# A change to a kernel

A Trainium2 kernel in raw Bass. Each change is traced through the code before it is run; then its result is given, and at the end why.

## The inputs

From the reference program:

~~~python
kernel_name = 'mk_xattn_seq_d2_seqx_r4_d86a6b'
~~~

The reference program's inputs, by name, type and shape:

~~~text
x: float32 [16, 512, 256]
ctx_1024: float32 [16, 64, 256]
itok_BxS_0_255: int32 [16, 512]
L0_xattn_gamma_q: float32 [256]
L0_xattn_gamma_kv: float32 [256]
L0_xattn_Wq: float32 [256, 256]
L0_xattn_Wk: float32 [256, 256]
L0_xattn_Wv: float32 [256, 256]
L0_xattn_Wo: float32 [256, 256]
L1_xattn_Wq: float32 [256, 256]
L1_xattn_bq: float32 [256]
L1_xattn_Wk: float32 [256, 256]
L1_xattn_bk: float32 [256]
L1_xattn_Wv: float32 [256, 256]
L1_xattn_bv: float32 [256]
L1_xattn_Wf: float32 [256, 256]
L1_xattn_bf: float32 [256]
L1_xattn_ln_gamma: float32 [256]
L1_xattn_ln_beta: float32 [256]
~~~

## The kernel

This version passes the check below. Parts that the changes do not touch are left out, as marked.

~~~python
import concourse.bass as bass
from concourse import mybir
from contextlib import ExitStack
B, T, D, K, H = 16, 512, 256, 64, 16
HD = D // H
P = 128
DC = D // P
TT = T // P
PAIRS = H // 2
HPH = H // DC
EPS_RMS = 1.1920929e-07
EPS_DEN = 1e-06
LN_EPS = 1e-05
CT = B * K // P
RING = 4
C_ID, C_HEAD, C_HALF, C_DEN, C_POS, C_END = 0, 128, 136, 138, 234, 236
def xattn_pair(nc: bass.Bass, xT, ctx, ctxT, idx, gq, gkv, wq0T, wk0T, wv0T, wo0T,
               wq1, bq1, wk1, bk1, wv1, bv1, wf1, bf1, ln_g, ln_b, consts, out):
    f32 = mybir.dt.float32
    f32r = mybir.dt.float32r
    i32 = mybir.dt.int32
    ALU = mybir.AluOpType
    ACT = mybir.ActivationFunctionType
    AX = mybir.AxisListType
    es = ExitStack()
    with es:
        def sb(name, shape, dt=f32):
            return es.enter_context(nc.sbuf_tensor(name, shape, dt))
        def sem(name):
            return es.enter_context(nc.semaphore(name))
        cst = sb("cst", [P, C_END])
        ident = cst[:, C_ID:C_ID + P]
        head_mask = cst[:, C_HEAD:C_HEAD + HPH]
        half_mask = cst[:, C_HALF:C_HALF + 2]
        den_sel = cst[:, C_DEN:C_DEN + 96].rearrange("p (s c) -> p s c", s=3)
# ... lines 36 to 44 left out
        x_ring = sb("x_ring", [P, RING, DC, T])
# ... lines 46 to 49 left out
        w_hi = {n: sb("wh_" + n, [P, DC, D], f32r) for n in ("q0", "o0", "q1")}
        w_lo = {n: sb("wl_" + n, [P, DC, D], f32r) for n in ("q0", "o0", "q1")}
        k0_hi = sb("k0_hi", [P, DC, B * K], f32r)
        k0_lo = sb("k0_lo", [P, DC, B * K], f32r)
        kb_hi = sb("kb_hi", [P, DC, HPH * K], f32r)
        kb_lo = sb("kb_lo", [P, DC, HPH * K], f32r)
# ... lines 56 to 60 left out
        x_hi = sb("x_hi", [P, DC, T], f32r)
        x_lo = sb("x_lo", [P, DC, T], f32r)
        q0_hi = sb("q0_hi", [P, DC, T], f32r)
        q0_lo = sb("q0_lo", [P, DC, T], f32r)
        w = sb("w", [P, PAIRS, T])
        den_sb = sb("den_sb", [P, T])
# ... lines 67 to 69 left out
        o_hi = sb("o_hi", [P, DC, T], f32r)
        o_lo = sb("o_lo", [P, DC, T], f32r)
        xp_hi = sb("xp_hi", [P, DC, T], f32r)
        xp_lo = sb("xp_lo", [P, DC, T], f32r)
# ... lines 74 to 88 left out
        xsq, rep_sb, oT, _, xpT, q1T, _, _ = (bufs[:, n, :].rearrange("p (c t) -> p c t", c=DC) for n in range(8))
# ... lines 90 to 102 left out
        ps = es.enter_context(nc.psum_tensor("ps", [P, 8, 512], f32))
# ... lines 104 to 111 left out
        above_ready, mask_ready, xsq_ready, xh_ready, xl_ready = map(sem, (
            "above_ready", "mask_ready", "xsq_ready", "xh_ready", "xl_ready"))
        q0_mm, q0h_ready, q0l_ready, s_mm, relu_done, w_ready = map(sem, (
            "q0_mm", "q0h_ready", "q0l_ready", "s_mm", "relu_done", "w_ready"))
        den_mm, num_mm, den_cp, denT_mm, dmin_ready, dcl_ready, rden_ready = map(sem, (
            "den_mm", "num_mm", "den_cp", "denT_mm", "dmin_ready", "dcl_ready", "rden_ready"))
        rexp_ready, rep_mm, rep_cp, o_ready, oh_ready, ol_ready = map(sem, (
            "rexp_ready", "rep_mm", "rep_cp", "o_ready", "oh_ready", "ol_ready"))
        xp_mm, xp_ready, xph_ready, xpl_ready, q1_mm, q1_ready, sc_mm = map(sem, (
            "xp_mm", "xp_ready", "xph_ready", "xpl_ready", "q1_mm", "q1_ready", "sc_mm"))
        smax_ready, sdiff_ready, ex_ready, ssum_ready, rsum_ready, enf_ready, enh_ready, en_ready = map(sem, (
            "smax_ready", "sdiff_ready", "ex_ready", "ssum_ready", "rsum_ready", "enf_ready", "enh_ready", "en_ready"))
        eT_mm, eT_ready, z_mm = map(sem, ("eT_mm", "eT_ready", "z_mm"))
# ... lines 125 to 128 left out
        FIRST_STEADY, LAST_STEADY = 2, B - 1
        def steps(engine, step):
            step(0, None, None)
            step(1, 0, None)
            with engine.Fori(FIRST_STEADY, LAST_STEADY) as i:
                step(i, i - 1, i - 2)
            step(B - 1, B - 2, B - 3, last=True)
            step(None, B - 1, B - 2)
            step(None, None, B - 1)
        def first(n):
            return isinstance(n, int) and n == 0
        def f32_view(t):
            return t.bitcast(f32)
        RESULTS = ["act"] * 4 + ["act"] * 4 + ["dve"] * 4 + ["act"] * CT + ["dve"] * CT
        K1, V1, K0, V0, VF = 0, 4, 8, 12, 12 + CT
        def copied_until(n, engine):
            return sum(e == engine for e in RESULTS[:n + 1])
        @block.sync
        def _(sp):
            def weight(name, src, done):
                sp.dma_start(raw[name], src.rearrange("(c p) e -> p c e", p=P)).then_inc(done, 16)
            def load(i):
                sp.dma_start(x_ring[:, i % RING, :, :], xT[i].rearrange("(c p) t -> p c t", p=P)).then_inc(x_in, 16)
                sp.dma_start(idx_ring[:, i % RING, :], idx[i].partition_broadcast(P)).then_inc(idx_in, 16)
            for i, v in enumerate((gq, gkv, bq1, bk1, bv1)):
                sp.dma_start(vec[:, i, :], v).then_inc(consts_in, 16)
            sp.dma_start(cst[:, :], consts).then_inc(consts_in, 16)
            weight("k1", wk1, wk1_in)
            sp.dma_start(ctxT_sb, ctxT.rearrange("(c p) n -> p c n", p=P)).then_inc(ctxT_in, 16)
            sp.dma_start(ctx_sb, ctx.rearrange("(t p) d -> p t d", p=P)).then_inc(ctx_in, 16)
            weight("v1", wv1, wv1_in)
            weight("k0", wk0T, w0_in)
# ... lines 161 to 166 left out
            for t, v in ((bf_row, bf1), (lng_row, ln_g), (lnb_row, ln_b)):
                sp.dma_start(t[:, :], v.partition_broadcast(P)).then_inc(w1_in, 16)
            sp.wait_ge(prep_act, copied_until(VF - 1, "act"))
            for half in range(2):
                for odd in range(2):
                    sp.dma_start(v0d[half * K:(half + 1) * K, odd::2, :], v0n[odd * K:(odd + 1) * K, :, :]).then_inc(v0d_in, 16)
            sp.wait_ge(x_in, 16)
            sp.wait_ge(idx_in, 16)
            load(1)
            sp.wait_ge(prep_dve, copied_until(VF + CT - 1, "dve"))
            sp.wait_ge(weights_ready, 3)
            for half in range(2):
                for odd in range(2):
                    sp.dma_start(vfd[half * K:(half + 1) * K, odd::2, :], vfn[odd * K:(odd + 1) * K, :, :]).then_inc(vfd_in, 16)
            for i in range(2, RING):
                sp.wait_ge(x_in, 16 * i)
                sp.wait_ge(idx_in, 16 * i)
                load(i)
            with sp.Fori(1, B - RING + 1) as read:
                sp.wait_ge(mask_ready, read)
                sp.wait_ge(xp_ready, read)
                sp.wait_ge(x_in, 16 * read + 16 * (RING - 1))
                sp.wait_ge(idx_in, 16 * read + 16 * (RING - 1))
                load(read + (RING - 1))
        @block.gpsimd
        def _(pool):
            G = nc.gpsimd
# ... lines 194 to 196 left out
            G.memset(k1T[:, :, B * K:], 0.0).then_inc(k1_padded, 1)
            pool.wait_ge(cms_done, CT)
            G.tensor_scalar(cmean[:, :], cms[:, :], 1.0 / D, EPS_RMS, ALU.mult, ALU.add).then_inc(cmean_done, 1)
            pool.wait_ge(cmean_done, 1)
            pool.wait_ge(half_set, 3)
            G.tensor_tensor(crs[:, :], cmean[:, :], minus_half[:, :], ALU.pow).then_inc(crs_done, 1)
            def build_kblk(f):
                for table, blk in ((k0_hi, kb_hi), (k0_lo, kb_lo)):
                    for g in range(DC):
                        i = G.tensor_tensor(blk[:, g, :].rearrange("p (h k) -> p h k", k=K),
                                            f32_view(table[:, g, bass.ts(f, K)]).unsqueeze(1).broadcast_to([P, HPH, K]),
                                            head_mask.unsqueeze(2).broadcast_to([P, HPH, K]), ALU.mult)
                i.then_inc(kblk_ready, 1)
            def build_vblk(f):
                G.tensor_tensor(vblk[:, :, :].rearrange("p c (j d) -> p c j d", j=2),
                                v0d[:, f, :].rearrange("p (c j d) -> p c j d", j=2, d=HD),
                                half_mask.unsqueeze(1).unsqueeze(3).broadcast_to([P, PAIRS, 2, HD]),
                                ALU.mult).then_inc(vblk_ready, 1)
            def split_x_lo(f):
                pool.wait_ge(xh_ready, f + 1)
                G.tensor_tensor(x_lo[:, :, :], x_ring[:, f % RING, :, :], f32_view(x_hi[:, :, :]), ALU.subtract).then_inc(xl_ready, 1)
            pool.wait_ge(consts_in, 16 * 6)
            split_x_lo(0)
            pool.wait_ge(prep_dve, copied_until(V0 - 1, "dve"))
            build_kblk(0)
            pool.wait_ge(v0d_in, 16 * 4)
            build_vblk(0)
            def step(f, b, n, last=False):
                if n is not None:
                    pool.wait_ge(var_ready, n + 1)
                    G.tensor_tensor(veps[:, :], var[:, :], ln_eps[:, :], ALU.add).then_inc(veps_ready, 1)
                    pool.wait_ge(veps_ready, n + 1)
                    G.tensor_tensor(rstd[:, :], veps[:, :], minus_half[:, 0:TT], ALU.pow).then_inc(rstd_ready, 1)
                    pool.wait_ge(rstd_ready, n + 1)
                    pool.wait_ge(nmean_ready, n + 1)
                    G.tensor_tensor(nbias[:, :], nmean[:, :], rstd[:, :], ALU.mult).then_inc(nbias_ready, 1)
                if f is not None and not last:
                    split_x_lo(f + 1)
                if n is not None:
                    pool.wait_ge(zn_ready, n + 1)
                    if not first(n):
                        pool.wait_ge(out_done, 16 * n)
                    G.tensor_tensor(zo, zn, lng_row[:, :].unsqueeze(1).broadcast_to([P, TT, D]), ALU.mult).then_inc(zg_ready, 1)
                    pool.wait_ge(zg_ready, n + 1)
                    G.tensor_tensor(zo, zo, lnb_row[:, :].unsqueeze(1).broadcast_to([P, TT, D]), ALU.add).then_inc(zo_ready, 1)
                    pool.wait_ge(zo_ready, n + 1)
                    pool.dma_start(out[n].rearrange("(j p) d -> p j d", p=P), zo).then_inc(out_done, 16)
                if f is not None and not last:
                    pool.wait_ge(s_mm, 4 * f + 4)
                    build_kblk(f + 1)
                    pool.wait_ge(num_mm, f + 1)
                    build_vblk(f + 1)
                if f is not None:
                    if b is not None:
                        pool.wait_ge(z_mm, b + 1)
                    else:
                        pool.wait_ge(vfd_in, 16 * 4)
                    G.tensor_tensor(vf_hi[:, :], vfd[:, f, :], zeros[:, :], ALU.add).then_inc(vfh_ready, 1)
            steps(pool, step)
            pool.wait_ge(out_done, 16 * B)
        @block.tensor
        def _(pe):
            mm = nc.tensor.matmul
            def result(n, parts):
                if n >= 4:
                    owner = RESULTS[n - 4]
                    pe.wait_ge(prep_act if owner == "act" else prep_dve, copied_until(n - 4, owner))
                for i, (stationary, moving, cols) in enumerate(parts):
                    last = mm(ps[:, 4 + n % 4, 0:cols], stationary, moving, start=(i == 0), stop=(i == len(parts) - 1))
                last.then_inc(prep_mm, 1)
            def transposed(n0, name, src):
                for e in range(DC):
                    for n in range(2):
                        result(n0 + 2 * e + n, [(raw[name][:, c, e * P:(e + 1) * P], src[:, c, n * 512:(n + 1) * 512], 512)
                                                for c in range(DC)])
# ... lines 272 to 277 left out
            for t in range(CT):
# ... lines 279 to 281 left out
                for c in range(DC):
                    last = nc.tensor.transpose(ps[:, t % 4, c * P:(c + 1) * P], kn[:, t, c * P:(c + 1) * P], ident)
                last.then_inc(knT_mm, 1)
            pe.wait_ge(knT_cp, CT)
            pe.wait_ge(folded, 3)
# ... lines 287 to 289 left out
            pe.wait_ge(w1_in, 16 * 6)
            pe.wait_ge(prep_act, copied_until(K0 - 1, "act"))
            for t in range(CT):
                result(VF + t, [(v1T[:, c, t * P:(t + 1) * P], raw["f1"][:, c, :], D) for c in range(DC)])
            pe.wait_ge(prep_dve, copied_until(VF + CT - 1, "dve"))
            pe.wait_ge(weights_ready, 3)
            pe.wait_ge(k1_padded, 1)
            def split_product(o, hi, lo, m_hi, m_lo, chunks):
                for n, c in enumerate(chunks):
                    mm(o, hi(c), m_hi(c), start=(n == 0), stop=False)
                    mm(o, hi(c), m_lo(c), start=False, stop=False)
                    last = mm(o, lo(c), m_hi(c), start=False, stop=(n == len(chunks) - 1))
                return last
            def project(bank0, name, m_hi, m_lo, done):
                for e in range(DC):
                    last = split_product(ps[:, bank0 + e, :],
                                         lambda c: w_hi[name][:, c, e * P:(e + 1) * P],
                                         lambda c: w_lo[name][:, c, e * P:(e + 1) * P],
                                         lambda c: m_hi[:, c, :], lambda c: m_lo[:, c, :], range(DC))
                last.then_inc(done, 1)
            def scores(f, b, pairs):
                for c in pairs:
                    if c == 2 and b is not None:
                        pe.wait_ge(xp_ready, b + 1)
                    if c >= 4 and c % 2 == 0:
                        pe.wait_ge(relu_done, 4 * f + (c - 4) // 2 + 1)
                    cols = slice((c % 4) * P, (c % 4 + 1) * P)
                    last = split_product(ps[:, c % 4, :], lambda g: kb_hi[:, g, cols], lambda g: kb_lo[:, g, cols],
                                         lambda g: q0_hi[:, g, :], lambda g: q0_lo[:, g, :], [c // 4])
                    if c % 2:
                        last.then_inc(s_mm, 1)
            def step(f, b, n, last=False):
                if f is not None:
                    pe.wait_ge(xh_ready, f + 1)
                    pe.wait_ge(xl_ready, f + 1)
                    project(0, "q0", x_hi, x_lo, q0_mm)
                if b is not None:
                    pe.wait_ge(oh_ready, 2 * b + 2)
                    pe.wait_ge(ol_ready, 2 * b + 2)
                    project(2, "o0", o_hi, o_lo, xp_mm)
                if f is not None:
                    pe.wait_ge(q0h_ready, f + 1)
                    pe.wait_ge(q0l_ready, f + 1)
                    pe.wait_ge(kblk_ready, f + 1)
                    scores(f, b, range(0, 4))
                    scores(f, b, range(4, PAIRS))
                if b is not None:
                    pe.wait_ge(xph_ready, b + 1)
                    pe.wait_ge(xpl_ready, b + 1)
                    if not first(b):
                        pe.wait_ge(zn_ready, b)
                    project(6, "q1", xp_hi, xp_lo, q1_mm)
                def numerators(g):
                    for q in range(4):
                        i = mm(ps[32 * q:32 * q + 32, 4 + g, :], vblk[:, 4 * g + q, :], w[:, 4 * g + q, :],
                               start=True, stop=True)
                    return i
                def denominators(g):
                    for q in range(4):
                        i = mm(ps[32 * q:32 * q + 32, 6, :], den_sel[:, g, :], w[:, 4 * g + q, :],
                               start=(g == 0), stop=(g == DC - 1 and q > 0))
                    return i
                if f is not None:
                    pe.wait_ge(vblk_ready, f + 1)
                    if b is not None:
                        pe.wait_ge(o_ready, 2 * b + 2)
                    pe.wait_ge(w_ready, 4 * f + 2)
                    numerators(0)
                if b is not None:
                    pe.wait_ge(q1_ready, b + 1)
                if f is not None:
                    denominators(0)
                if b is not None:
                    for j in range(TT):
                        for c in range(DC):
                            i = mm(ps[:, 7, j * P:(j + 1) * P], q1T[:, c, j * P:(j + 1) * P],
                                   k1T[:, c, bass.ds(b * K, 2 * K)], start=(c == 0), stop=(c == DC - 1))
                    i.then_inc(sc_mm, 1)
                if f is not None:
                    pe.wait_ge(w_ready, 4 * f + 4)
                    denominators(1)
                    pe.wait_ge(xsq_ready, f + 1)
                    for c in range(DC):
                        i = mm(ps[0:32, 6, :], den_sel[:, 2, :], xsq[:, c, :], start=False, stop=(c == DC - 1))
                    i.then_inc(den_mm, 1)
                    numerators(1).then_inc(num_mm, 1)
                    pe.wait_ge(den_cp, f + 1)
                    for j in range(TT):
                        i = nc.tensor.transpose(ps[:, 6, j * P:(j + 1) * P], den_sb[:, j * P:(j + 1) * P], ident)
                    i.then_inc(denT_mm, 1)
                if b is not None:
                    pe.wait_ge(en_ready, b + 1)
                    for j in range(TT):
                        i = nc.tensor.transpose(ps[:, 7, j * P:(j + 1) * P],
                                                f32_view(en[:, j, :, :]).rearrange("p a k -> p (a k)"), ident)
                    i.then_inc(eT_mm, 1)
                    if f is not None:
                        pe.wait_ge(dcl_ready, f + 1)
                    for j in range(TT):
                        if j == 2:
                            pe.wait_ge(eT_ready, b + 1)
                        for c in range(DC):
                            at = (j % 2) * D + c * P
                            mm(ps[:, 6 + j // 2, at:at + P], xpT[:, c, j * P:(j + 1) * P], ident,
                               is_transpose=True, start=(at == 0), stop=False, skip_group_check=True)
                if f is not None:
                    pe.wait_ge(rexp_ready, f + 1)
                    for g in range(DC):
                        for j in range(TT):
                            i = nc.tensor.transpose(ps[:, 2 + g, j * P:(j + 1) * P], rexp[:, j, g * P:(g + 1) * P], ident)
                        i.then_inc(rep_mm, 1)
                if b is not None:
# ... lines 402 to 410 left out
        def _(act):
            A = nc.scalar.activation
            act.wait_ge(consts_in, 16 * 6)
            act.wait_ge(ctx_in, 16)
            for t in range(CT):
                if t:
                    act.wait_ge(cms_done, t)
                A(csq, ctx_sb[:, t, :], ACT.Square, accum_out=cms[:, t:t + 1]).then_inc(cms_done, 1)
            def copy_out(n, dst, cols, func, **kw):
                act.wait_ge(prep_mm, n + 1)
                return A(dst, ps[:, 4 + n % 4, 0:cols], func, **kw)
            for n0, dst, bias in ((K1, k1T, 3), (V1, v1T, 4)):
# ... lines 423 to 426 left out
            for t in range(CT):
                act.wait_ge(knT_mm, t + 1)
                A(knT[:, :, t * P:(t + 1) * P], ps[:, t % 4, 0:D].rearrange("p (c n) -> p c n", c=DC), ACT.Copy).then_inc(knT_cp, 1)
            for e in range(DC):
                for h in range(2):
                    copy_out(K0 + 2 * e + h, k0_hi[:, e, h * 512:(h + 1) * 512], 512, ACT.Copy).then_inc(k0h_cp, 1)
            for t in range(CT):
                copy_out(V0 + t, v0n[:, t, :], D, ACT.Copy).then_inc(prep_act, 1)
            def split_x_hi(f):
                act.wait_ge(x_in, 16 * f + 16)
                if not first(f):
                    act.wait_ge(q0_mm, f)
                A(x_hi[:, :, :], x_ring[:, f % RING, :, :], ACT.Copy).then_inc(xh_ready, 1)
            def square(f, k):
                act.wait_ge(relu_done, 4 * f + k + 1)
                A(w[:, 2 * k:2 * k + 2, :], w[:, 2 * k:2 * k + 2, :], ACT.Square).then_inc(w_ready, 1)
            split_x_hi(0)
            def step(f, b, n, last=False):
                if f is not None:
                    act.wait_ge(q0_mm, f + 1)
                    A(q0_hi[:, :, :], ps[:, 0:2, :], ACT.Copy).then_inc(q0h_ready, 1)
                    if not last:
                        split_x_hi(f + 1)
                    if not first(f):
                        act.wait_ge(den_mm, f)
                    A(xsq, x_ring[:, f % RING, :, :], ACT.Square).then_inc(xsq_ready, 1)
                if n is not None:
                    act.wait_ge(z_mm, n + 1)
                    act.wait_ge(nbias_ready, n + 1)
                    if not first(n):
                        act.wait_ge(zg_ready, n)
                    for j in range(TT):
                        i = A(zn[:, j, :], ps[:, 6 + j // 2, (j % 2) * D:(j % 2 + 1) * D], ACT.Identity,
                              bias=nbias[:, j:j + 1], scale=rstd[:, j:j + 1])
                    i.then_inc(zn_ready, 1)
                if b is not None:
                    act.wait_ge(xp_ready, b + 1)
                    A(xp_hi[:, :, :], xpT, ACT.Copy).then_inc(xph_ready, 1)
                if f is not None:
                    for k in range(4):
                        square(f, k)
                if b is not None:
                    act.wait_ge(q1_mm, b + 1)
                    for e in range(DC):
                        i = A(q1T[:, e, :], ps[:, 6 + e, :], ACT.Gelu, bias=vec[:, 2, e:e + 1])
                    i.then_inc(q1_ready, 1)
                    act.wait_ge(sdiff_ready, b + 1)
                    A(ex[:, :, :], sdiff[:, :, :], ACT.Exp).then_inc(ex_ready, 1)
                if f is not None:
                    act.wait_ge(den_mm, f + 1)
                    A(den_sb[:, :], ps[:, 6, :], ACT.Copy).then_inc(den_cp, 1)
                if b is not None:
                    act.wait_ge(eT_mm, b + 1)
                    A(eT[:, :], ps[:, 7, :], ACT.Copy).then_inc(eT_ready, 1)
                if f is not None:
                    for g in range(DC):
                        act.wait_ge(rep_mm, 2 * f + g + 1)
                        A(rep_sb[:, g, :], ps[:, 2 + g, :], ACT.Copy).then_inc(rep_cp, 1)
                    for g in range(DC):
                        act.wait_ge(o_ready, 2 * f + g + 1)
                        A(o_hi[:, g, :], oT[:, g, :], ACT.Copy).then_inc(oh_ready, 1)
            steps(act, step)
        @block.vector
        def _(dve):
            V = nc.vector
            dve.wait_ge(consts_in, 16 * 6)
            dve.wait_ge(w0_in, 16 * 3)
            for n, g in (("k0", 1), ("v0", 1), ("q0", 0)):
                for c in range(DC):
                    last = V.tensor_scalar(raw[n][:, c, :], raw[n][:, c, :], vec[:, g, c:c + 1], None, ALU.mult)
                last.then_inc(folded, 1)
            dve.wait_ge(crs_done, 1)
            for t in range(CT):
# ... lines 500 to 502 left out
            for i, n in enumerate(("q0", "o0", "q1")):
                V.tensor_copy(w_hi[n][:, :, :], raw[n]).then_inc(weights_hi, 1)
                dve.wait_ge(weights_hi, i + 1)
                V.tensor_tensor(w_lo[n][:, :, :], raw[n], f32_view(w_hi[n][:, :, :]), ALU.subtract).then_inc(weights_ready, 1)
            for e in range(DC):
                for h in range(2):
                    dve.wait_ge(k0h_cp, 2 * e + h + 1)
                    V.tensor_tensor(k0_lo[:, e, h * 512:(h + 1) * 512], ps[:, 4 + (K0 + 2 * e + h) % 4, :],
                                    f32_view(k0_hi[:, e, h * 512:(h + 1) * 512]), ALU.subtract).then_inc(prep_dve, 1)
            for t in range(CT):
                dve.wait_ge(prep_mm, VF + t + 1)
                V.tensor_tensor(vfn[:, t, :], ps[:, 4 + (VF + t) % 4, 0:D], bf_row[:, :], ALU.add).then_inc(prep_dve, 1)
            def build_mask(f):
                dve.wait_ge(idx_in, 16 * f + 16)
                V.tensor_scalar(above[:, :], idx_ring[:, f % RING, :], pos, -1.0, ALU.subtract, ALU.is_ge).then_inc(above_ready, 1)
                dve.wait_ge(above_ready, f + 1)
                V.scalar_tensor_tensor(mask[:, :], idx_ring[:, f % RING, :], pos1, above[:, :], ALU.is_le, ALU.mult).then_inc(mask_ready, 1)
            build_mask(0)
            def relu_mask(f, k):
                dve.wait_ge(s_mm, 4 * f + k + 1)
                V.scalar_tensor_tensor(w[:, 2 * k:2 * k + 2, :], ps[:, 2 * (k % 2):2 * (k % 2) + 2, :], 0.0,
                                       mask[:, :].unsqueeze(1).broadcast_to([P, 2, T]), ALU.max, ALU.mult).then_inc(relu_done, 1)
            def step(f, b, n, last=False):
                if f is not None:
                    dve.wait_ge(q0h_ready, f + 1)
                    V.tensor_tensor(q0_lo[:, :, :], ps[:, 0:2, :], f32_view(q0_hi[:, :, :]), ALU.subtract).then_inc(q0l_ready, 1)
                if b is not None:
                    dve.wait_ge(xp_mm, b + 1)
                    V.tensor_tensor(xpT, ps[:, 2:4, :], x_ring[:, b % RING, :, :], ALU.add).then_inc(xp_ready, 1)
                if f is not None:
                    dve.wait_ge(mask_ready, f + 1)
                    if not first(f):
                        dve.wait_ge(num_mm, f)
                    relu_mask(f, 0)
                    relu_mask(f, 1)
                if b is not None:
                    dve.wait_ge(vfh_ready, b + 1)
                    V.tensor_tensor(vf_lo[:, :], vfd[:, b, :], f32_view(vf_hi[:, :]), ALU.subtract).then_inc(vf_ready, 1)
                    dve.wait_ge(xph_ready, b + 1)
                    V.tensor_tensor(xp_lo[:, :, :], xpT, f32_view(xp_hi[:, :, :]), ALU.subtract).then_inc(xpl_ready, 1)
                if f is not None:
                    relu_mask(f, 2)
                    relu_mask(f, 3)
                    if not last:
                        build_mask(f + 1)
                if b is not None:
                    dve.wait_ge(sc_mm, b + 1)
                    sc = ps[:, 7, :].rearrange("p (j n) -> p j n", n=P)[:, :, 0:K]
                    def per_row(t):
                        return t[:, :].unsqueeze(2).broadcast_to([P, TT, K])
                    V.tensor_reduce(smax[:, :], sc, AX.X, ALU.max).then_inc(smax_ready, 1)
                    dve.wait_ge(smax_ready, b + 1)
                    V.tensor_tensor(sdiff[:, :, :], sc, per_row(smax), ALU.subtract).then_inc(sdiff_ready, 1)
                    dve.wait_ge(ex_ready, b + 1)
                    V.tensor_reduce(ssum[:, :], ex[:, :, :], AX.X, ALU.add).then_inc(ssum_ready, 1)
                    dve.wait_ge(ssum_ready, b + 1)
                    V.reciprocal(rsum[:, :], ssum[:, :]).then_inc(rsum_ready, 1)
                    dve.wait_ge(rsum_ready, b + 1)
                    V.tensor_tensor(enf[:, :, :], ex[:, :, :], per_row(rsum), ALU.mult).then_inc(enf_ready, 1)
                    dve.wait_ge(enf_ready, b + 1)
                    V.tensor_copy(en[:, :, 0, :], enf[:, :, :]).then_inc(enh_ready, 1)
                    dve.wait_ge(enh_ready, b + 1)
                    V.tensor_tensor(en[:, :, 1, :], enf[:, :, :], f32_view(en[:, :, 0, :]), ALU.subtract).then_inc(en_ready, 1)
                if f is not None:
                    dve.wait_ge(denT_mm, f + 1)
                    dT = ps[:, 6, :].rearrange("p (j q r) -> p j q r", j=TT, q=4)
                    V.tensor_scalar(dmin[:, :], dT[:, :, 0, 4], 16.0 * EPS_DEN / D, 16.0 * EPS_DEN * EPS_RMS,
                                    ALU.mult, ALU.add).then_inc(dmin_ready, 1)
                    dve.wait_ge(dmin_ready, f + 1)
                    for g in range(DC):
                        i = V.tensor_tensor(dcl[:, :, HPH * g:HPH * (g + 1)].rearrange("p j (q i) -> p j q i", i=2),
                                            dT[:, :, :, 2 * g:2 * g + 2],
                                            dmin[:, :].unsqueeze(2).unsqueeze(3).broadcast_to([P, TT, 4, 2]), ALU.max)
                    i.then_inc(dcl_ready, 1)
                    dve.wait_ge(dcl_ready, f + 1)
                    V.reciprocal(rden[:, :, :], dcl[:, :, :]).then_inc(rden_ready, 1)
                    dve.wait_ge(rden_ready, f + 1)
# ... lines 580 to 585 left out
                    for g in range(DC):
                        dve.wait_ge(oh_ready, 2 * f + g + 1)
                        V.tensor_tensor(o_lo[:, g, :], oT[:, g, :], f32_view(o_hi[:, g, :]), ALU.subtract).then_inc(ol_ready, 1)
                if b is not None:
                    dve.wait_ge(z_mm, b + 1)
# ... lines 591 to 595 left out
                    V.tensor_tensor(mean_gap[:, :], mean_e, mean_o, ALU.subtract)
                    V.scalar_tensor_tensor(nmean2[:, :], mean_e, -1.0, mean_o, ALU.mult, ALU.subtract)
                    V.tensor_tensor(m2_sum[:, :], m2_e, m2_o, ALU.add).then_inc(parts_ready, 1)
                    dve.wait_ge(parts_ready, b + 1)
                    V.scalar_tensor_tensor(gap_sq[:, :], mean_gap[:, :], 0.25, mean_gap[:, :], ALU.mult, ALU.mult).then_inc(gap_ready, 1)
                    V.tensor_scalar(nmean[:, :], nmean2[:, :], 0.5, None, ALU.mult).then_inc(nmean_ready, 1)
                    dve.wait_ge(gap_ready, b + 1)
                    V.scalar_tensor_tensor(var[:, :], m2_sum[:, :], 1.0 / D, gap_sq[:, :], ALU.mult, ALU.add).then_inc(var_ready, 1)
            steps(dve, step)
def shape_constants():
    import numpy as np
    c = np.zeros((P, C_END), np.float32)
    r = np.arange(P)
    c[r, C_ID + r] = 1.0
    c[r, C_HEAD + r // HD] = 1.0
    c[r, C_HALF + r // K] = 1.0
    for s in range(2):
        c[r, C_DEN + 32 * s + 2 * s + r // K] = 1.0
    c[:, C_DEN + 64 + 4] = 1.0
    c[:, C_POS] = r % K
    c[:, C_POS + 1] = r % K + 1
    return c
def kernel(**inputs):
# ... lines 619 to 622 left out
    def by_partition(v):
        return np.ascontiguousarray(v.reshape(DC, P).T)
# ... lines 625 to 638 left out
    args = [nc.dram_tensor(k, v.shape, mybir.dt.from_np(v.dtype), kind="ExternalInput").ap() for k, v in arrays.items()]
    args.append(nc.dram_tensor("out", (B, T, D), mybir.dt.float32, kind="ExternalOutput").ap())
# ... lines 641 to 644 left out
~~~

## The check

Each version is built for the chip and then run in the instruction-level simulator with its race detector on. The run must end, and the outputs must be finite and agree with the reference within bounds. A version can fail by a data race, a semaphore race, a deadlock, NaN or inf, wrong values, a read of memory that it has not written, or a refusal by the build. The simulator fills memory that was never written with NaN and refuses most reads of bytes that still belong to an earlier tile. The race detector takes semaphore waits and drains, with what follows from them, as order. Queue order serves between TensorE's matmuls and transposes, except in the row-tile case below; on another engine it does not order a compute instruction's write after an earlier compute instruction's read, whatever the distance. It also counts as data races, when nothing orders them, two engines on one PSUM bank and 32-partition quadrant, reads included; two matmuls from different row tiles of one tiling mode into one bank and quadrant; and two Pool instructions in which different Q7 cores both read or both write the same 16 partitions, the cores being counted from each operand's start partition. A wait on an engine's compute instruction covers its earlier compute instructions. Most reads of SBUF or PSUM bytes last written under another tensor's name are refused, padding included.

## Change 1, to the kernel above

~~~diff
--- before.py
+++ after.py
@@ -135,6 +135,18 @@
             step(B - 1, B - 2, B - 3, last=True)
             step(None, B - 1, B - 2)
             step(None, None, B - 1)
+        def steps_turned(engine, head, tail):
+            head(0, None)
+            tail(0, None)
+            head(1, 0)
+            tail(1, 0)
+            head(FIRST_STEADY, FIRST_STEADY - 1)
+            with engine.Fori(FIRST_STEADY, LAST_STEADY) as i:
+                tail(i, i - 1)
+                head(i + 1, i)
+            tail(B - 1, B - 2, last=True)
+            head(None, B - 1)
+            tail(None, B - 1)
         def first(n):
             return isinstance(n, int) and n == 0
         def f32_view(t):
@@ -184,7 +196,7 @@
                 load(i)
             with sp.Fori(1, B - RING + 1) as read:
                 sp.wait_ge(mask_ready, read)
-                sp.wait_ge(xp_ready, read)
+                sp.wait_ge(xp_ready, 2 * read)
                 sp.wait_ge(x_in, 16 * read + 16 * (RING - 1))
                 sp.wait_ge(idx_in, 16 * read + 16 * (RING - 1))
                 load(read + (RING - 1))
@@ -213,8 +225,8 @@
                                 half_mask.unsqueeze(1).unsqueeze(3).broadcast_to([P, PAIRS, 2, HD]),
                                 ALU.mult).then_inc(vblk_ready, 1)
             def split_x_lo(f):
-                pool.wait_ge(xh_ready, f + 1)
-                G.tensor_tensor(x_lo[:, :, :], x_ring[:, f % RING, :, :], f32_view(x_hi[:, :, :]), ALU.subtract).then_inc(xl_ready, 1)
+                pool.wait_ge(xh_ready, 2 * f + 2)
+                G.tensor_tensor(x_lo[:, :, :], x_ring[:, f % RING, :, :], f32_view(x_hi[:, :, :]), ALU.subtract).then_inc(xl_ready, 2)
             pool.wait_ge(consts_in, 16 * 6)
             split_x_lo(0)
             pool.wait_ge(prep_dve, copied_until(V0 - 1, "dve"))
@@ -294,51 +306,46 @@
             pe.wait_ge(prep_dve, copied_until(VF + CT - 1, "dve"))
             pe.wait_ge(weights_ready, 3)
             pe.wait_ge(k1_padded, 1)
-            def split_product(o, hi, lo, m_hi, m_lo, chunks):
-                for n, c in enumerate(chunks):
-                    mm(o, hi(c), m_hi(c), start=(n == 0), stop=False)
-                    mm(o, hi(c), m_lo(c), start=False, stop=False)
-                    last = mm(o, lo(c), m_hi(c), start=False, stop=(n == len(chunks) - 1))
-                return last
-            def project(bank0, name, m_hi, m_lo, done):
-                for e in range(DC):
-                    last = split_product(ps[:, bank0 + e, :],
-                                         lambda c: w_hi[name][:, c, e * P:(e + 1) * P],
-                                         lambda c: w_lo[name][:, c, e * P:(e + 1) * P],
-                                         lambda c: m_hi[:, c, :], lambda c: m_lo[:, c, :], range(DC))
-                last.then_inc(done, 1)
+            def project(bank0, name, m_hi, m_lo, ready_hi, ready_lo, i, done):
+                for c in range(DC):
+                    pe.wait_ge(ready_hi, 2 * i + c + 1)
+                    pe.wait_ge(ready_lo, 2 * i + c + 1)
+                    for e in range(DC):
+                        o = ps[:, bank0 + e, :]
+                        hi, lo = (t[name][:, c, e * P:(e + 1) * P] for t in (w_hi, w_lo))
+                        mm(o, hi, m_hi[:, c, :], start=(c == 0), stop=False)
+                        mm(o, lo, m_hi[:, c, :], start=False, stop=False)
+                        last = mm(o, hi, m_lo[:, c, :], start=False, stop=(c == DC - 1))
+                        if c == DC - 1:
+                            last.then_inc(done, 1)
             def scores(f, b, pairs):
                 for c in pairs:
+                    if c == 0 or c == HPH // 2:
+                        pe.wait_ge(q0h_ready, 2 * f + c // 4 + 1)
+                        pe.wait_ge(q0l_ready, 2 * f + c // 4 + 1)
                     if c == 2 and b is not None:
-                        pe.wait_ge(xp_ready, b + 1)
+                        pe.wait_ge(xp_ready, 2 * b + 2)
                     if c >= 4 and c % 2 == 0:
                         pe.wait_ge(relu_done, 4 * f + (c - 4) // 2 + 1)
                     cols = slice((c % 4) * P, (c % 4 + 1) * P)
-                    last = split_product(ps[:, c % 4, :], lambda g: kb_hi[:, g, cols], lambda g: kb_lo[:, g, cols],
-                                         lambda g: q0_hi[:, g, :], lambda g: q0_lo[:, g, :], [c // 4])
+                    o, g = ps[:, c % 4, :], c // 4
+                    mm(o, kb_hi[:, g, cols], q0_hi[:, g, :], start=True, stop=False)
+                    mm(o, kb_lo[:, g, cols], q0_hi[:, g, :], start=False, stop=False)
+                    last = mm(o, kb_hi[:, g, cols], q0_lo[:, g, :], start=False, stop=True)
                     if c % 2:
                         last.then_inc(s_mm, 1)
             def step(f, b, n, last=False):
                 if f is not None:
-                    pe.wait_ge(xh_ready, f + 1)
-                    pe.wait_ge(xl_ready, f + 1)
-                    project(0, "q0", x_hi, x_lo, q0_mm)
-                if b is not None:
-                    pe.wait_ge(oh_ready, 2 * b + 2)
-                    pe.wait_ge(ol_ready, 2 * b + 2)
-                    project(2, "o0", o_hi, o_lo, xp_mm)
-                if f is not None:
-                    pe.wait_ge(q0h_ready, f + 1)
-                    pe.wait_ge(q0l_ready, f + 1)
+                    project(0, "q0", x_hi, x_lo, xh_ready, xl_ready, f, q0_mm)
+                if b is not None:
+                    project(2, "o0", o_hi, o_lo, oh_ready, ol_ready, b, xp_mm)
+                if f is not None:
                     pe.wait_ge(kblk_ready, f + 1)
-                    scores(f, b, range(0, 4))
-                    scores(f, b, range(4, PAIRS))
-                if b is not None:
-                    pe.wait_ge(xph_ready, b + 1)
-                    pe.wait_ge(xpl_ready, b + 1)
+                    scores(f, b, range(PAIRS))
+                if b is not None:
                     if not first(b):
                         pe.wait_ge(zn_ready, b)
-                    project(6, "q1", xp_hi, xp_lo, q1_mm)
+                    project(6, "q1", xp_hi, xp_lo, xph_ready, xpl_ready, b, q1_mm)
                 def numerators(g):
                     for q in range(4):
                         i = mm(ps[32 * q:32 * q + 32, 4 + g, :], vblk[:, 4 * g + q, :], w[:, 4 * g + q, :],
@@ -346,7 +353,7 @@
                     return i
                 def denominators(g):
                     for q in range(4):
-                        i = mm(ps[32 * q:32 * q + 32, 6, :], den_sel[:, g, :], w[:, 4 * g + q, :],
+                        i = mm(ps[32 * q:32 * q + 32, 0, :], den_sel[:, g, :], w[:, 4 * g + q, :],
                                start=(g == 0), stop=(g == DC - 1 and q > 0))
                     return i
                 if f is not None:
@@ -355,11 +362,10 @@
                         pe.wait_ge(o_ready, 2 * b + 2)
                     pe.wait_ge(w_ready, 4 * f + 2)
                     numerators(0)
+                    pe.wait_ge(relu_done, 4 * f + 3)
+                    denominators(0)
                 if b is not None:
                     pe.wait_ge(q1_ready, b + 1)
-                if f is not None:
-                    denominators(0)
-                if b is not None:
                     for j in range(TT):
                         for c in range(DC):
                             i = mm(ps[:, 7, j * P:(j + 1) * P], q1T[:, c, j * P:(j + 1) * P],
@@ -370,28 +376,29 @@
                     denominators(1)
                     pe.wait_ge(xsq_ready, f + 1)
                     for c in range(DC):
-                        i = mm(ps[0:32, 6, :], den_sel[:, 2, :], xsq[:, c, :], start=False, stop=(c == DC - 1))
+                        i = mm(ps[0:32, 0, :], den_sel[:, 2, :], xsq[:, c, :], start=False, stop=(c == DC - 1))
                     i.then_inc(den_mm, 1)
                     numerators(1).then_inc(num_mm, 1)
                     pe.wait_ge(den_cp, f + 1)
                     for j in range(TT):
-                        i = nc.tensor.transpose(ps[:, 6, j * P:(j + 1) * P], den_sb[:, j * P:(j + 1) * P], ident)
+                        i = nc.tensor.transpose(ps[:, 0, j * P:(j + 1) * P], den_sb[:, j * P:(j + 1) * P], ident)
                     i.then_inc(denT_mm, 1)
-                if b is not None:
+                def back(j):
+                    for c in range(DC):
+                        at = (j % 2) * D + c * P
+                        mm(ps[:, 6 + j // 2, at:at + P], xpT[:, c, j * P:(j + 1) * P], ident,
+                           is_transpose=True, start=(at == 0), stop=False, skip_group_check=True)
+                if b is not None:
+                    back(0)
+                    back(1)
                     pe.wait_ge(en_ready, b + 1)
                     for j in range(TT):
                         i = nc.tensor.transpose(ps[:, 7, j * P:(j + 1) * P],
                                                 f32_view(en[:, j, :, :]).rearrange("p a k -> p (a k)"), ident)
                     i.then_inc(eT_mm, 1)
-                    if f is not None:
-                        pe.wait_ge(dcl_ready, f + 1)
-                    for j in range(TT):
-                        if j == 2:
-                            pe.wait_ge(eT_ready, b + 1)
-                        for c in range(DC):
-                            at = (j % 2) * D + c * P
-                            mm(ps[:, 6 + j // 2, at:at + P], xpT[:, c, j * P:(j + 1) * P], ident,
-                               is_transpose=True, start=(at == 0), stop=False, skip_group_check=True)
+                    pe.wait_ge(eT_ready, b + 1)
+                    back(2)
+                    back(3)
                 if f is not None:
                     pe.wait_ge(rexp_ready, f + 1)
                     for g in range(DC):
@@ -435,16 +442,17 @@
             def split_x_hi(f):
                 act.wait_ge(x_in, 16 * f + 16)
                 if not first(f):
-                    act.wait_ge(q0_mm, f)
-                A(x_hi[:, :, :], x_ring[:, f % RING, :, :], ACT.Copy).then_inc(xh_ready, 1)
+                    act.wait_ge(q0_mm, 2 * f)
+                A(x_hi[:, :, :], x_ring[:, f % RING, :, :], ACT.Copy).then_inc(xh_ready, 2)
             def square(f, k):
                 act.wait_ge(relu_done, 4 * f + k + 1)
                 A(w[:, 2 * k:2 * k + 2, :], w[:, 2 * k:2 * k + 2, :], ACT.Square).then_inc(w_ready, 1)
             split_x_hi(0)
             def step(f, b, n, last=False):
                 if f is not None:
-                    act.wait_ge(q0_mm, f + 1)
-                    A(q0_hi[:, :, :], ps[:, 0:2, :], ACT.Copy).then_inc(q0h_ready, 1)
+                    for g in range(DC):
+                        act.wait_ge(q0_mm, 2 * f + g + 1)
+                        A(q0_hi[:, g, :], ps[:, g, :], ACT.Copy).then_inc(q0h_ready, 1)
                     if not last:
                         split_x_hi(f + 1)
                     if not first(f):
@@ -460,21 +468,26 @@
                               bias=nbias[:, j:j + 1], scale=rstd[:, j:j + 1])
                     i.then_inc(zn_ready, 1)
                 if b is not None:
-                    act.wait_ge(xp_ready, b + 1)
-                    A(xp_hi[:, :, :], xpT, ACT.Copy).then_inc(xph_ready, 1)
-                if f is not None:
-                    for k in range(4):
-                        square(f, k)
-                if b is not None:
-                    act.wait_ge(q1_mm, b + 1)
+                    for g in range(DC):
+                        act.wait_ge(xp_ready, 2 * b + g + 1)
+                        A(xp_hi[:, g, :], xpT[:, g, :], ACT.Copy).then_inc(xph_ready, 1)
+                if f is not None:
+                    square(f, 0)
+                    square(f, 1)
+                if b is not None:
                     for e in range(DC):
+                        act.wait_ge(q1_mm, 2 * b + e + 1)
                         i = A(q1T[:, e, :], ps[:, 6 + e, :], ACT.Gelu, bias=vec[:, 2, e:e + 1])
                     i.then_inc(q1_ready, 1)
+                if f is not None:
+                    square(f, 2)
+                    square(f, 3)
+                if b is not None:
                     act.wait_ge(sdiff_ready, b + 1)
                     A(ex[:, :, :], sdiff[:, :, :], ACT.Exp).then_inc(ex_ready, 1)
                 if f is not None:
                     act.wait_ge(den_mm, f + 1)
-                    A(den_sb[:, :], ps[:, 6, :], ACT.Copy).then_inc(den_cp, 1)
+                    A(den_sb[:, :], ps[:, 0, :], ACT.Copy).then_inc(den_cp, 1)
                 if b is not None:
                     act.wait_ge(eT_mm, b + 1)
                     A(eT[:, :], ps[:, 7, :], ACT.Copy).then_inc(eT_ready, 1)
@@ -522,13 +535,15 @@
                 dve.wait_ge(s_mm, 4 * f + k + 1)
                 V.scalar_tensor_tensor(w[:, 2 * k:2 * k + 2, :], ps[:, 2 * (k % 2):2 * (k % 2) + 2, :], 0.0,
                                        mask[:, :].unsqueeze(1).broadcast_to([P, 2, T]), ALU.max, ALU.mult).then_inc(relu_done, 1)
-            def step(f, b, n, last=False):
-                if f is not None:
-                    dve.wait_ge(q0h_ready, f + 1)
-                    V.tensor_tensor(q0_lo[:, :, :], ps[:, 0:2, :], f32_view(q0_hi[:, :, :]), ALU.subtract).then_inc(q0l_ready, 1)
-                if b is not None:
-                    dve.wait_ge(xp_mm, b + 1)
-                    V.tensor_tensor(xpT, ps[:, 2:4, :], x_ring[:, b % RING, :, :], ALU.add).then_inc(xp_ready, 1)
+            def head(f, b):
+                if f is not None:
+                    for g in range(DC):
+                        dve.wait_ge(q0h_ready, 2 * f + g + 1)
+                        V.tensor_tensor(q0_lo[:, g, :], ps[:, g, :], f32_view(q0_hi[:, g, :]), ALU.subtract).then_inc(q0l_ready, 1)
+                if b is not None:
+                    for g in range(DC):
+                        dve.wait_ge(xp_mm, 2 * b + g + 1)
+                        V.tensor_tensor(xpT[:, g, :], ps[:, 2 + g, :], x_ring[:, b % RING, g, :], ALU.add).then_inc(xp_ready, 1)
                 if f is not None:
                     dve.wait_ge(mask_ready, f + 1)
                     if not first(f):
@@ -538,13 +553,15 @@
                 if b is not None:
                     dve.wait_ge(vfh_ready, b + 1)
                     V.tensor_tensor(vf_lo[:, :], vfd[:, b, :], f32_view(vf_hi[:, :]), ALU.subtract).then_inc(vf_ready, 1)
-                    dve.wait_ge(xph_ready, b + 1)
-                    V.tensor_tensor(xp_lo[:, :, :], xpT, f32_view(xp_hi[:, :, :]), ALU.subtract).then_inc(xpl_ready, 1)
+                    for g in range(DC):
+                        dve.wait_ge(xph_ready, 2 * b + g + 1)
+                        V.tensor_tensor(xp_lo[:, g, :], xpT[:, g, :], f32_view(xp_hi[:, g, :]), ALU.subtract).then_inc(xpl_ready, 1)
                 if f is not None:
                     relu_mask(f, 2)
                     relu_mask(f, 3)
-                    if not last:
-                        build_mask(f + 1)
+            def tail(f, b, last=False):
+                if f is not None and not last:
+                    build_mask(f + 1)
                 if b is not None:
                     dve.wait_ge(sc_mm, b + 1)
                     sc = ps[:, 7, :].rearrange("p (j n) -> p j n", n=P)[:, :, 0:K]
@@ -565,7 +582,7 @@
                     V.tensor_tensor(en[:, :, 1, :], enf[:, :, :], f32_view(en[:, :, 0, :]), ALU.subtract).then_inc(en_ready, 1)
                 if f is not None:
                     dve.wait_ge(denT_mm, f + 1)
-                    dT = ps[:, 6, :].rearrange("p (j q r) -> p j q r", j=TT, q=4)
+                    dT = ps[:, 0, :].rearrange("p (j q r) -> p j q r", j=TT, q=4)
                     V.tensor_scalar(dmin[:, :], dT[:, :, 0, 4], 16.0 * EPS_DEN / D, 16.0 * EPS_DEN * EPS_RMS,
                                     ALU.mult, ALU.add).then_inc(dmin_ready, 1)
                     dve.wait_ge(dmin_ready, f + 1)
@@ -601,7 +618,7 @@
                     V.tensor_scalar(nmean[:, :], nmean2[:, :], 0.5, None, ALU.mult).then_inc(nmean_ready, 1)
                     dve.wait_ge(gap_ready, b + 1)
                     V.scalar_tensor_tensor(var[:, :], m2_sum[:, :], 1.0 / D, gap_sq[:, :], ALU.mult, ALU.add).then_inc(var_ready, 1)
-            steps(dve, step)
+            steps_turned(dve, head, tail)
 def shape_constants():
     import numpy as np
     c = np.zeros((P, C_END), np.float32)
~~~

### Trace

1. The diff, hunk by hunk.
 - `steps_turned`: a rotated driver for VectorE with `head`/`tail`.
 - sync: `xp_ready` threshold becomes `2 * read`.
 - Pool `split_x_lo`: waits `xh_ready` at 2f+2, increments `xl_ready` by 2.
 - PE `project`: chunk loop outside, bank loop inside, per-chunk waits, one `done` increment per bank.
 - PE `scores`: takes over the `q0h_ready`/`q0l_ready` waits, at c == 0 and c == HPH // 2; banks `c % 4`.
 - PE step: the whole-tensor waits before `scores` and `project` are removed.
 - `denominators`, the xsq matmuls and the den transposes move from bank 6 to bank 0; a `relu_done` wait is added.
 - `back(j)`: xpT transposes into banks 6 and 7, two of them earlier, without the `dcl_ready` wait.
 - ACT: q0_hi, xp_hi and Gelu go per chunk; squares are split around Gelu; den_sb reads bank 0.
 - VectorE: q0_lo, xpT and xp_lo go per chunk; dT reads bank 0.

2. Does the rotated VectorE loop cover the same trips? Calls are head(0), tail(0), head(1,0), tail(1,0), head(2,1), then i = 2..14: tail(i,i-1), head(i+1,i). The last trip issues head(15,14); then come tail(15,14,last), head(None,15), tail(None,15). That is the sequence of `steps`, with `build_mask` still after relu 3. `last` goes only to a tail, which alone uses it. The order is unchanged.

3. Do counts agree? `xh_ready` and `xl_ready` rise by 2 per f, so PE's 2f+1 and 2f+2 are both met by one increment from a single producer. `q0_mm` rises twice per f, and `split_x_hi(f)` waits for 2f, the second increment of f-1. `xp_ready` rises twice per b, and sync waits for `2 * read`. `oh_ready` and `ol_ready` already rose twice per step. `xph_ready`, `xpl_ready`, `q0h_ready` and `q0l_ready` now rise once per chunk. `q1_mm` is waited at 2b+e+1. All agree.

4. `project` in detail, f = 0, banks 0 and 1. c = 0 writes three matmuls in bank 0, then three in bank 1; c = 1 does the same. `start=(c == 0)` goes to the first of each bank. The flag clears only that bank's bits, by the Trainium skill's PSUM page, so the two interleaved groups do not clear each other. After the last bank 0 matmul `q0_mm` = 1 and ACT reads bank 0 while PE finishes bank 1; those are different banks. Then `q0_mm` = 2 and ACT may read bank 1. VectorE reads bank g only after `q0h_ready` 2f+g+1, so it never meets ACT on one bank. This half is ordered.

5. `scores` at f = 0: HPH = 16 // 2 = 8, so HPH // 2 = 4. At c = 0 PE waits `q0h_ready` >= 1 and `q0l_ready` >= 1, which says that ACT and VectorE have finished with bank 0. The three matmuls of c = 0 overwrite `ps[:, 0, :]`, which is safe. Next c = 1: no condition fires (not 0 or 4, not 2, not c >= 4). Its output is `o = ps[:, c % 4, :]`, bank 1, with `start=True`.

 Who still needs bank 1? ACT's `A(q0_hi[:, g, :], ps[:, g, :], ACT.Copy)` with g = 1, giving `q0h_ready` = 2, and VectorE's `V.tensor_tensor(q0_lo[:, g, :], ps[:, g, :], ...)` with g = 1, giving `q0l_ready` = 2. PE waits for value 2 of these only at c == 4, after it has written bank 1.

6. Could another wait close this? Between `project(0, ...)` and c = 1 PE waits on `oh_ready`/`ol_ready` for b, and on `kblk_ready` f+1. At f = 0, b is None, so only `kblk_ready` >= 1 remains; Pool's `build_kblk(0)` waits `prep_dve`, earlier VectorE work, not q0_lo. In a middle trip, say f = 5, b = 4: `ol_ready` reaches 10 from VectorE's o_lo in the previous tail, issued before head(5,4) and so before q0_lo. `kblk_ready` 6 follows `s_mm` 20, also of the previous step. The `xp_ready` wait at c = 2 would cover q0_lo, because VectorE issues xpT after it, but it stands one pair too late. VectorE's `q0l_ready` = 2f+1 covers only the g = 0 subtraction, and the g = 1 one follows it. The removed line `pe.wait_ge(q0l_ready, f + 1)` used to cover both banks. Nothing replaces it for bank 1.

 So the write of c = 1 and the reads of bank 1 by ACT and VectorE are unordered. They share all quadrants too, and the PSUM page states that a TensorE write against a read on one bank and quadrant collides. The detector needs no particular timing for this; no wait exists in any trip with f.

7. Remaining places: denominators in bank 0. `pe.wait_ge(relu_done, 4 * f + 3)` comes after relu 2, the last reader of bank 0. ACT copies it after `den_mm`, the transposes wait `den_cp`, and VectorE reads dT. The next write of bank 0 is project q0 of f+1, after PE's `rexp_ready` wait. The lines that make rexp are left out, so that link rests on an unseen line.

8. `back(0)` and `back(1)` write bank 6 after `q1_ready` covered the Gelu reads; den no longer lives there. `back(2)` writes bank 7 after `eT_ready`, when ACT has read it. Those close. For xpT, `back` reads what VectorE wrote before `xp_ready`, and PE passed `xp_ready` in `scores` or `xph_ready` before q1.

9. Deadlock? Squares 0 and 1 precede Gelu on ACT, and PE's `w_ready` 4f+2 with `relu_done` 4f+3 needs only relu 0..2. relu 2 follows xp_lo, which needs `xph_ready`, which needs `xp_ready`, all issued earlier. `q1_mm` is issued on PE before numerators(0). No cycle appears.

10. Weighing: the counts, the rotation and the bank 0 move hold up as far as printed. The fault is in `scores`: bank 1 is overwritten at c = 1 while the wait for `q0h_ready`/`q0l_ready` 2f+2 stands at c = 4. It is met in the first step and in every step, with a missing order rather than an unlucky schedule. The wrong values it could cause come behind the detector's report, so a data race on PSUM bank 1 is the forecast.

Verdict before the run: it fails with a data race (chance of passing: 3 in 100).

### Result

The version failed with a data race.

~~~text
PsumBankConflict: PSUM bank conflict (core 0): PE WRITE(ps) and the earlier Activation READ(ps) both use PSUM bank 1, partitions 0-31, and nothing orders them: the earlier instruction is Activation instruction #39 and engine PE is only synchronized with Activation instructions through #38.
Prior Instruction I-1162 : ACT Activation wait:S[q0_mm]>=2 out=[dt.float32r@q0_hi_set+512:[[1024, 128], [1, 512]]] in=[dt.float32@ps_set+512:[[4096, 128], [1, 512]], 0, 1, 0] func=ActivationFunctionType.Copy  update:S[q0h_ready]++1
Current Instruction I-458 :  PE Matmult out=[dt.float32@ps_set+512:[[4096, 128], [1, 512]]] in=[dt.float32r@q0_hi_set:[[1024, 128], [1, 512]], dt.float32r@kb_hi_set+128:[[1024, 128], [1, 128]]] start_tensor_calc=True stop_tensor_calc=False tile_size=(128, 128) tile_position=(0, 0) 
~~~

## Trying a fix

Steps 5 and 6 found it: I-458 is the f = 0, c = 1 write (`ps_set+512`, `kb_hi_set+128`), and I-1162, Activation #39, is the g = 1 copy awaiting `q0_mm` 2. PE is synchronized through #38 only, so chunk 1's waits must precede c = 1.

~~~diff
--- before.py
+++ after.py
@@ -321,7 +321,7 @@
             def scores(f, b, pairs):
                 for c in pairs:
-                    if c == 0 or c == HPH // 2:
-                        pe.wait_ge(q0h_ready, 2 * f + c // 4 + 1)
-                        pe.wait_ge(q0l_ready, 2 * f + c // 4 + 1)
+                    if c < DC:
+                        pe.wait_ge(q0h_ready, 2 * f + c + 1)
+                        pe.wait_ge(q0l_ready, 2 * f + c + 1)
                     if c == 2 and b is not None:
                         pe.wait_ge(xp_ready, 2 * b + 2)
~~~

At c = 1 PE now waits for 2f+2 on both semaphores, so both readers of bank 1 are done before it is overwritten, and the chunk 1 operands used from c = 4 are covered too. Neither awaited instruction depends on `scores` of the same step, so no cycle arises. Banks 2 and 3 are held by `xp_ready` 2b+2. The remaining risk is a second fault behind left-out lines, such as the rexp link before bank 0 is rewritten. Chance of passing: 88 in 100.

The patched version passed the check.

The run confirms that the two moved waits suffice in the simulator; the patched version was not run on a chip. The patch cures the fault. What it gives up is that pair 1 can no longer run ahead of the second q0 chunk, and that order is needed. Pairs 2 and 3 already waited for that chunk through `xp_ready` where `b` is not None, since VectorE issues xpT after q0_lo. The forecast's `xp_ready` 2b+2 applies only where `b` is not None.

## Why change 1 failed

Two engines on one PSUM bank and quadrant need an order, by the check's terms and the Trainium skill's PSUM page. In the original kernel, whole-tensor waits before `scores` covered both banks.

A run on the chip could go wrong: the PSUM page gives a collision error with wrong reads, and a late read would see scores in place of q0.

The trace in hindsight. Step 5 decided it, and step 6 rightly found no other wait that covers bank 1. The message settles the ACT half of that finding; the VectorE half follows from the code only. Step 7 left the link through `rexp_ready` to unseen lines. The patched version leaves the bank 0 denominators as they were and passes, so that doubt showed no fault in the simulator.

To carry over. When a whole-tensor wait is split into per-chunk waits, check each one against the memory about to be overwritten as well as the operand about to be read, and put it before whichever comes first unless another wait already gives that order: here bank 1 was overwritten at c = 1 but its chunk was first read as an operand at c = 4.
